# Splitting the final weighted combine of the expert outputs between VectorE, ScalarE and GpSimd

A Trainium2 kernel in raw Bass, reviewed for correctness before it was run.

## The reference

~~~python
import numpy as np
import jax
import jax.numpy as jnp
def _softmax(x, axis=-1):
    return jax.nn.softmax(x, axis=axis)
def _gelu(x):
    return jax.nn.gelu(x, approximate=True)
def _silu(x):
    return jax.nn.silu(x)
def _sigmoid(x):
    return jax.nn.sigmoid(x)
def _layernorm(x, axis=-1, eps=1e-05):
    m = jnp.mean(x, axis=axis, keepdims=True)
    v = jnp.var(x, axis=axis, keepdims=True)
    return (x - m) / jnp.sqrt(v + eps)
def _scatter_add(tgt, idx, src, axis=0):
    return tgt.at[idx].add(src)
def _segment_sum(src, seg, n):
    return jax.ops.segment_sum(src, seg, n)
kernel_name = 'mk_xattn_ffn_d2_seqx_r8_a9daf9'
def setup_inputs(seed: int=0):
    np.random.seed(seed)
    _w = jnp.asarray
    def _rec_inputs():
        import jax
        import jax.numpy as jnp
        _rk = jax.random.key(seed)
        x = 0.5 + 0.2887 * jax.random.normal(jax.random.fold_in(_rk, 1), (4, 256, 256), jnp.float32)
        _lenS = 256 - jax.random.randint(jax.random.fold_in(_rk, 7), (4,), 0, max(1, 256 // 4) + 1, jnp.int32)
        _lenS2 = 256 - jax.random.randint(jax.random.fold_in(_rk, 8), (4,), 0, max(1, 256 // 4) + 1, jnp.int32)
        _ctx_512P = jax.random.normal(jax.random.fold_in(_rk, 11), (4, 16, 64), jnp.float32)
        _ctx_512c = jax.random.dirichlet(jax.random.fold_in(_rk, 511), 0.3 * jnp.ones((16,), jnp.float32), (4, 256))
        _ctx_512t = jnp.einsum('bsk,bkd->bsd', _ctx_512c, _ctx_512P)
        _ctx_512t = _ctx_512t * jax.lax.rsqrt(jnp.mean(jnp.square(_ctx_512t)) + 1e-12) * 0.953939
        ctx_512 = 7.22013e-05 + 1.00017 * (_ctx_512t + 0.3 * jax.random.normal(jax.random.fold_in(_rk, 611), (4, 256, 64), jnp.float32))
        return (x, ctx_512)
    x, ctx_512 = _rec_inputs()
    def _L0_xattn_setup():
        import jax, jax.numpy as jnp
        import numpy as np
        P_ASEM = 0.6
        key = jax.random.key(seed)
        k1, k2, k3 = jax.random.split(key, 3)
        B, N, D = (8, 256, 64)
        x = jax.random.normal(k1, (B, N, D), dtype=jnp.float32)
        adj = jax.random.uniform(k2, (B, N, N), dtype=jnp.float32)
        bound = 1.0 / np.sqrt(2 * D)
        W = jax.random.uniform(k3, (1, 2 * D), dtype=jnp.float32, minval=-bound, maxval=bound)
        b = jnp.zeros((1,), dtype=jnp.float32)
        return {'x': x, 'adj': adj, 'W': W, 'b': b}
    _L0_xattn_all = _L0_xattn_setup()
    _L0_xattn_in = {k: v for k, v in _L0_xattn_all.items() if k in ('W', 'b')}
    del _L0_xattn_all
    def _L0_ffn_setup():
        import jax, jax.numpy as jnp
        import numpy as np
        TOP_K = 2
        key = jax.random.key(seed)
        ks = jax.random.split(key, 6)
        B, S, H, F, E = (1, 256, 256, 176, 8)
        Fs = 2 * F
        std = jnp.float32(0.02)
        return {'hidden_states': jax.random.normal(ks[0], (B, S, H), jnp.float32), 'gate_weight': jax.random.normal(ks[1], (E, H), jnp.float32) * std, 'gate_up_weights': jax.random.normal(ks[2], (E, 2 * F, H), jnp.float32) * std, 'down_weights': jax.random.normal(ks[3], (E, H, F), jnp.float32) * std, 'shared_gate_up': jax.random.normal(ks[4], (2 * Fs, H), jnp.float32) * std, 'shared_down': jax.random.normal(ks[5], (H, Fs), jnp.float32) * std}
    _L0_ffn_all = _L0_ffn_setup()
    _L0_ffn_in = {k: v for k, v in _L0_ffn_all.items() if k in ('gate_weight', 'gate_up_weights', 'down_weights', 'shared_gate_up', 'shared_down')}
    del _L0_ffn_all
    def _L1_xattn_setup():
        import jax, jax.numpy as jnp
        import numpy as np
        B, N, D = (16, 256, 64)
        H = 4
        TOP_K_RATIO = 0.3
        key = jax.random.key(seed)
        k1, k2, k3, k4 = jax.random.split(key, 4)
        h = jax.random.normal(k1, (B, N, D), dtype=jnp.float32)
        adj_raw = jax.random.uniform(k2, (B, N, N), dtype=jnp.float32)
        lim = 1.0 / np.sqrt(D)
        Wq = jax.random.uniform(k3, (D, D), minval=-lim, maxval=lim, dtype=jnp.float32)
        Wk = jax.random.uniform(k4, (D, D), minval=-lim, maxval=lim, dtype=jnp.float32)
        gamma_raw = jnp.float32(-0.85)
        return {'h': h, 'adj_raw': adj_raw, 'Wq': Wq, 'Wk': Wk, 'gamma_raw': gamma_raw}
    _L1_xattn_all = _L1_xattn_setup()
    _L1_xattn_in = {k: v for k, v in _L1_xattn_all.items() if k in ('Wq', 'Wk', 'gamma_raw')}
    del _L1_xattn_all
    def _L1_ffn_setup():
        import jax, jax.numpy as jnp
        import numpy as np
        B, S, H = (2, 256, 256)
        E, K, I = (64, 8, 96)
        def _moe_forward(hidden_states, gate_weight, w_gate, w_up, w_down):
            b, s, h = hidden_states.shape
            x = hidden_states.reshape(-1, h)
            logits = x.astype(jnp.float32) @ gate_weight.astype(jnp.float32).T
            scores = jax.nn.softmax(logits, axis=-1)
            topk_w, topk_idx = jax.lax.top_k(scores, K)
            topk_w = topk_w / jnp.sum(topk_w, axis=-1, keepdims=True)
            flat_ids = topk_idx.reshape(-1)
            expanded = jnp.repeat(x, K, axis=0)
            order = jnp.argsort(flat_ids)
            sorted_tokens = expanded[order]
            group_sizes = jnp.zeros((E,), jnp.int32).at[flat_ids].add(1)
            g = jax.lax.ragged_dot(sorted_tokens, w_gate, group_sizes)
            u = jax.lax.ragged_dot(sorted_tokens, w_up, group_sizes)
            out = jax.lax.ragged_dot(jax.nn.silu(g) * u, w_down, group_sizes)
            inv = jnp.argsort(order)
            outs = out[inv].reshape(-1, K, h)
            y = jnp.sum(outs * topk_w[:, :, None], axis=1)
            return y.reshape(b, s, h)
        key = jax.random.key(seed)
        k0, k1, k2, k3, k4 = jax.random.split(key, 5)
        hidden_states = jax.random.normal(k0, (B, S, H), dtype=jnp.float32)
        gate_weight = jax.random.normal(k1, (E, H), dtype=jnp.float32) * 0.02
        w_gate = jax.random.normal(k2, (E, H, I), dtype=jnp.float32) * 0.02
        w_up = jax.random.normal(k3, (E, H, I), dtype=jnp.float32) * 0.02
        w_down = jax.random.normal(k4, (E, I, H), dtype=jnp.float32) * 0.02
        return {'hidden_states': hidden_states, 'gate_weight': gate_weight, 'w_gate': w_gate, 'w_up': w_up, 'w_down': w_down}
    _L1_ffn_all = _L1_ffn_setup()
    _L1_ffn_in = {k: v for k, v in _L1_ffn_all.items() if k in ('gate_weight', 'w_gate', 'w_up', 'w_down')}
    del _L1_ffn_all
    return {'x': x, 'ctx_512': ctx_512, 'L0_xattn_W': _L0_xattn_in['W'], 'L0_xattn_b': _L0_xattn_in['b'], 'L0_ffn_gate_weight': _L0_ffn_in['gate_weight'], 'L0_ffn_gate_up_weights': _L0_ffn_in['gate_up_weights'], 'L0_ffn_down_weights': _L0_ffn_in['down_weights'], 'L0_ffn_shared_gate_up': _L0_ffn_in['shared_gate_up'], 'L0_ffn_shared_down': _L0_ffn_in['shared_down'], 'L1_xattn_Wq': _L1_xattn_in['Wq'], 'L1_xattn_Wk': _L1_xattn_in['Wk'], 'L1_xattn_gamma_raw': _L1_xattn_in['gamma_raw'], 'L1_ffn_gate_weight': _L1_ffn_in['gate_weight'], 'L1_ffn_w_gate': _L1_ffn_in['w_gate'], 'L1_ffn_w_up': _L1_ffn_in['w_up'], 'L1_ffn_w_down': _L1_ffn_in['w_down']}
def reference(x, ctx_512, L0_xattn_W, L0_xattn_b, L0_ffn_gate_weight, L0_ffn_gate_up_weights, L0_ffn_down_weights, L0_ffn_shared_gate_up, L0_ffn_shared_down, L1_xattn_Wq, L1_xattn_Wk, L1_xattn_gamma_raw, L1_ffn_gate_weight, L1_ffn_w_gate, L1_ffn_w_up, L1_ffn_w_down):
    import jax
    import jax.numpy as jnp
    def _L0_xattn_ref(x, adj, W, b):
        import jax, jax.numpy as jnp
        import numpy as np
        P_ASEM = 0.6
        D = x.shape[-1]
        Wi = W[:, :D]
        Wj = W[:, D:]
        si = jnp.einsum('bnd,d->bn', x, Wi[0])
        sj = jnp.einsum('bnd,d->bn', x, Wj[0])
        xij = jax.nn.sigmoid(si[:, :, None] + sj[:, None, :] + b[0])
        return P_ASEM * xij + (1.0 - P_ASEM) * adj
    def _L0_ffn_ref(hidden_states, gate_weight, gate_up_weights, down_weights, shared_gate_up, shared_down):
        import jax, jax.numpy as jnp
        import numpy as np
        TOP_K = 2
        B, S, H = hidden_states.shape
        E, twoF, _ = gate_up_weights.shape
        F = twoF // 2
        T = B * S
        x = hidden_states.reshape(T, H)
        logits = x @ gate_weight.T
        scores = jax.nn.softmax(logits, axis=-1)
        topk_w, topk_idx = jax.lax.top_k(scores, TOP_K)
        combine = jnp.zeros((T, E), x.dtype).at[jnp.arange(T)[:, None], topk_idx].add(topk_w)
        gu = jnp.einsum('th,efh->tef', x, gate_up_weights)
        act = jax.nn.silu(gu[..., :F]) * gu[..., F:]
        y = jnp.einsum('tef,te,ehf->th', act, combine, down_weights)
        Fs = shared_gate_up.shape[0] // 2
        sgu = x @ shared_gate_up.T
        sact = jax.nn.silu(sgu[:, :Fs]) * sgu[:, Fs:]
        y = y + sact @ shared_down.T
        return y.reshape(B, S, H)
    def _L1_xattn_ref(h, adj_raw, Wq, Wk, gamma_raw):
        import jax, jax.numpy as jnp
        import numpy as np
        B, N, D = (16, 256, 64)
        H = 4
        TOP_K_RATIO = 0.3
        b, n, dm = h.shape
        d = dm // H
        Q = (h @ Wq.T).reshape(b, n, H, d).transpose(0, 2, 1, 3)
        K = (h @ Wk.T).reshape(b, n, H, d).transpose(0, 2, 1, 3)
        sim = jnp.einsum('bhnd,bhmd->bnm', Q, K) / (jnp.sqrt(jnp.float32(d)) * H)
        k = max(1, int(n * TOP_K_RATIO))
        topk_vals = jax.lax.top_k(sim, k)[0]
        threshold = topk_vals[:, :, -1:]
        sparse_mask = (sim >= threshold).astype(sim.dtype)
        A_learned = jax.nn.sigmoid(sim) * sparse_mask
        A_learned = (A_learned + jnp.swapaxes(A_learned, -1, -2)) * 0.5
        gamma = jax.nn.sigmoid(gamma_raw)
        return (1.0 - gamma) * adj_raw + gamma * A_learned
    def _L1_ffn_ref(hidden_states, gate_weight, w_gate, w_up, w_down):
        import jax, jax.numpy as jnp
        import numpy as np
        B, S, H = (2, 256, 256)
        E, K, I = (64, 8, 96)
        def _moe_forward(hidden_states, gate_weight, w_gate, w_up, w_down):
            b, s, h = hidden_states.shape
            x = hidden_states.reshape(-1, h)
            logits = x.astype(jnp.float32) @ gate_weight.astype(jnp.float32).T
            scores = jax.nn.softmax(logits, axis=-1)
            topk_w, topk_idx = jax.lax.top_k(scores, K)
            topk_w = topk_w / jnp.sum(topk_w, axis=-1, keepdims=True)
            flat_ids = topk_idx.reshape(-1)
            expanded = jnp.repeat(x, K, axis=0)
            order = jnp.argsort(flat_ids)
            sorted_tokens = expanded[order]
            group_sizes = jnp.zeros((E,), jnp.int32).at[flat_ids].add(1)
            g = jax.lax.ragged_dot(sorted_tokens, w_gate, group_sizes)
            u = jax.lax.ragged_dot(sorted_tokens, w_up, group_sizes)
            out = jax.lax.ragged_dot(jax.nn.silu(g) * u, w_down, group_sizes)
            inv = jnp.argsort(order)
            outs = out[inv].reshape(-1, K, h)
            y = jnp.sum(outs * topk_w[:, :, None], axis=1)
            return y.reshape(b, s, h)
        return _moe_forward(hidden_states, gate_weight, w_gate, w_up, w_down)
    x = x + _L0_xattn_ref(ctx_512, _layernorm(x, axis=-1), L0_xattn_W, L0_xattn_b)
    x = x + _L0_ffn_ref(_layernorm(x, axis=-1), L0_ffn_gate_weight, L0_ffn_gate_up_weights, L0_ffn_down_weights, L0_ffn_shared_gate_up, L0_ffn_shared_down)
    x = x + _L1_xattn_ref(ctx_512, _layernorm(x, axis=-1), L1_xattn_Wq, L1_xattn_Wk, L1_xattn_gamma_raw)
    x = x + _L1_ffn_ref(_layernorm(x, axis=-1), L1_ffn_gate_weight, L1_ffn_w_gate, L1_ffn_w_up, L1_ffn_w_down)
    return x
_drawn_inputs = setup_inputs
def setup_inputs(seed=0):
    import zlib
    import numpy as np
    out = dict(_drawn_inputs(seed))
    spreads = {}
    factors = {'L0_ffn_gate_weight': 8.0,
     'L0_ffn_gate_up_weights': 8.0,
     'L0_ffn_down_weights': 8.0,
     'L1_ffn_gate_weight': 8.0,
     'L1_ffn_w_gate': 8.0,
     'L1_ffn_w_up': 8.0,
     'L1_ffn_w_down': 8.0,
     'L0_ffn_shared_gate_up': 7.864,
     'L0_ffn_shared_down': 8.0,
     'L1_xattn_Wq': 4.826,
     'L1_xattn_Wk': 4.775}
    for name, (base, spread) in spreads.items():
        noise = np.random.default_rng([zlib.crc32(name.encode()), seed]).standard_normal(out[name].shape)
        drawn = base * np.exp(spread * noise) if base else spread * noise
        out[name] = jnp.asarray(drawn.astype(out[name].dtype))
    for name, factor in factors.items():
        out[name] = (out[name] * factor).astype(out[name].dtype)
    return out
~~~

## The kernel before

This version passed the check below.

Parts that the change does not touch are left out, as marked.

~~~python
from contextlib import ExitStack
import concourse.bass as bass
from concourse import mybir
F32 = mybir.dt.float32
F32R = mybir.dt.float32r
I32 = mybir.dt.int32
ALU = mybir.AluOpType
ACT = mybir.ActivationFunctionType
AX = mybir.AxisListType
P = 128
B, N, H = 4, 256, 256
D = 64
TILES = B * N // P
TPB = N // P
KH = H // P
EPS = 1e-5
P_ASEM = 0.6
E0, F0, FS = 8, 176, 352
Q0 = P // E0
RJ = F0 // Q0
SHARED = [P, P, FS - 2 * P]
NCH = len(SHARED) + RJ
NSH = len(SHARED)
GU = KH * 2 * P
BANKS = 4
AHEAD = 3
HIDS = 5
TOPK = 76
ROUNDS8 = -(-TOPK // 8)
HEADS = 4
SIM_SCALE = 1.0 / ((D // HEADS) ** 0.5 * HEADS)
E1, K1, F1 = 64, 8, 96
CAP = 192
SH = CAP // 2
MORE = -(-(B * N) // CAP)
BIG = float(1 << 20)
RANK_BITS = 10
RING = 4
UN = 2 * RING
NI = E1 // UN
SENT_LEVEL = 16 * TPB
HX = H + K1 + 1
PAIRS = E1 // 2
LOWEST = -3.0e38
ROUNDS = [[0, 0, 1, 1, 1, 1, 1, 1, 1, 1, 0, 0, 1, 1],
          [1, 0, 1, 0, 1, 1, 1, 1, 1, 0, 1, 1, 0, 1],
          [1, 0, 1, 0, 1, 1, 1, 1, 1, 0, 1, 1, 0, 1],
          [1, 0, 1, 0, 1, 1, 1, 1, 1, 0, 2, 1, 0, 0]]
LEARN_AT = [NCH - 1, NCH - 1, NCH - 1, NCH - 2]
assert all(sum(v) == ROUNDS8 for v in ROUNDS)
class Steps:
    def __init__(self, eng, sem, base=0):
        self.eng, self.sem, self.base, self.n = eng, sem, base, 0
    def add(self, ins):
        ins.then_inc(self.sem, 1)
        self.n += 1
    def wait(self):
        self.eng.wait_ge(self.sem, self.base + self.n)
    def link(self, *ins):
        for i in ins:
            self.add(i)
        self.wait()
def build(nc, ctxT_d, xp_d, small_d, qk_d, gu_d, dn_d, w1_d, wd_d, out):
    es = ExitStack()
    with es:
        def sb(name, shape, dt=F32, scope=es):
            return scope.enter_context(nc.sbuf_tensor(name, shape, dt))
        def sem(name):
            return es.enter_context(nc.semaphore(name))
        xs_dram = nc.dram_tensor("slots_in", [E1 * CAP, HX], F32, kind="Internal").ap()
        fill = xs_dram.rearrange("(a p q) h -> a p (q h)", p=P, q=8)
        FILLS = fill.shape[0]
        z_dram = nc.dram_tensor("levels_out", [K1 * B * N, H], F32, kind="Internal").ap()
# ... lines 74 to 121 left out
        AS = sb("AS", [P, 2 * TPB, N])
        A, S = AS[:, 0:TPB, :], AS[:, TPB:2 * TPB, :]
# ... lines 124 to 130 left out
        vt = sb("vt", [P, 2, TPB])
        x3 = sb("x3", [P, TILES, H])
        adj = x3
        xnT = x3[:, :, :].rearrange("p (b k) n -> p b k n", k=KH)
        rows3 = sb("rows3", [P, TILES, HX])
        xn3_all = rows3[:, :, 0:H]
# ... lines 137 to 157 left out
        XS = RING * 4 * HX
# ... lines 159 to 175 left out
        clamp = sb("clamp", [P, TILES, K1])
        w_now = sb("w_now", [P, TILES, K1])
        max_all = sb("max_all", [P, TILES])
        levels = sb("levels", [P, 2 * K1])
# ... lines 180 to 186 left out
        ovf_all = sb("ovf_all", [P, TILES, K1])
        gath = [x1, xn, gath2, sim, sim_t, gath5]
        LATE = len(gath)
        gath += [flat_ring[:, i * TILES * H:(i + 1) * TILES * H].rearrange("p (t h) -> p t h", t=TILES)
                 for i in range(K1 - LATE)]
        cnt64 = sb("cnt64", [P, E1])
# ... lines 193 to 203 left out
        bank = [es.enter_context(nc.psum_tensor(f"bank{i}", [P, 512], F32)) for i in range(8)]
# ... lines 205 to 274 left out
        sends_ready = sem("sends_ready")
        out_done = sem("out_done")
        zeros_ready = sem("zeros_ready")
        zero_fill = sem("zero_fill")
        zero_fill_out = sem("zero_fill_out")
        ld_w1 = [sem(f"ld_w1_{i}") for i in range(RING)]
        ld_xs = [sem(f"ld_xs_{i}") for i in range(RING)]
        st_z = [sem(f"st_z_{i}") for i in range(2)]
        z_row_ready = sem("z_row_ready")
        place_steps = sem("place_steps")
        places_ready = sem("places_ready")
        xs_tr = sem("xs_tr")
        xsT_high = sem("xsT_high")
        xsT_ready = sem("xsT_ready")
        w1_high = sem("w1_high")
        w1_ready = sem("w1_ready")
        gu1_done = sem("gu1_done")
        silu1_ready = sem("silu1_ready")
        hid1_ready = sem("hid1_ready")
        y1_done = sem("y1_done")
        ys_ready = sem("ys_ready")
        wexp_in = sem("wexp_in")
        wexp_ready = sem("wexp_ready")
        count_done = sem("count_done")
        chosen_counted = sem("chosen_counted")
        more_ready = sem("more_ready")
        plan_steps = sem("plan_steps")
        acc_steps = sem("acc_steps")
        pick_steps = sem("pick_steps")
        levels_ready = sem("levels_ready")
        levels_tr = sem("levels_tr")
        level_max_ready = sem("level_max_ready")
        level_row_done = sem("level_row_done")
        stores_ready = sem("stores_ready")
        ld_z = [sem(f"ld_z_{i}") for i in range(K1 - 1)]
        ld_z_last = [sem(f"ld_z_last_{i}") for i in range(4)]
        acc_done = sem("acc_done")
        staged = sem("staged")
        idled = sem("idled")
        sent_more = sem("sent_more")
        block = es.enter_context(nc.Block())
        GU_PARTS = [(0, 3), (3, 7), (7, NCH)]
        def gu_part(c):
            return [i for i, (c0, c1) in enumerate(GU_PARTS) if c0 <= c < c1][0]
        def rows_of(c):
            return SHARED[c] if c < NSH else P
        @block.sync
        def _(sp):
            def dma(dst, src, s):
                return sp.dma_start(dst, src).then_inc(s, 16)
            dma(ctxT[:, :], ctxT_d, ld_ctx)
            for b in range(B):
                dma(x1[:, b * TPB:(b + 1) * TPB, :].rearrange("p t h -> p (t h)"), xp_d[b], ld_x[b])
            for i, (c0, c1) in enumerate(GU_PARTS):
                dma(w_gu[:, c0:c1, :, :, :].rearrange("p c k g f -> p c (k g f)"),
                    gu_d[c0:c1].rearrange("c p f -> p c f"), ld_gu[i])
                if i == 0:
                    dma(w_dn[:, :, :].rearrange("p c h -> p (c h)"), dn_d, ld_dn)
            def load_weights(p, a):
                dma(w1_pair(a), w1_d[bass.ds(p, 1)].rearrange("a q f -> (a q) f"), ld_w1[a])
                dma(wd_sb[:, a, :, :].rearrange("p n h -> p (n h)"),
                    wd_d[bass.ds(p, 1)].rearrange("a f h -> (a f) h"), ld_w1[a])
            sp.wait_ge(zeros_ready, 2)
            for a in range(FILLS):
                dma(fill[a], zeros, zero_fill)
            for a in range(RING):
                load_weights(a, a)
            for a in range(K1):
                dma(z_level[a], zeros[:, 0:TILES * H], zero_fill_out)
            xs_pair = xs_dram.rearrange("(p n q s) h -> p q n (s h)", n=2, q=SH, s=2)
            out_tile = out.rearrange("b (t p) h -> (b t) p h", p=P)
            def one(v, p):
                return v[bass.ds(p, 1)].rearrange("a q n f -> (a q) n f")
            def load_rows(p, a):
                dma(xs_sb[:, a, :, :, :].rearrange("p n s h -> p n (s h)"), one(xs_pair, p), ld_xs[a])
            def experts(r):
                if not isinstance(r, int):
                    for a in range(RING):
                        load_rows(a, a)
                if isinstance(r, int):
                    for p in range(E1 // 2 - RING):
                        sp.wait_ge(y1_done, 2 * p + 2)
                        load_rows(p + RING, p % RING)
                        load_weights(p + RING, p % RING)
                    return
                with sp.Fori(0, NI - 1) as i:
                    for a in range(RING):
                        sp.wait_ge(y1_done, r * E1 + UN * i + 2 * a + 2)
                        load_rows(RING * (i + 1) + a, a)
                        load_weights(RING * (i + 1) + a, a)
            def load_level(lv, lands):
                to = gath[lv][:, :, :].rearrange("p t h -> p (t h)")
                if lv < K1 - 1:
                    dma(to, z_level[lv], lands[lv])
                else:
                    part = TILES * H // 4
                    for n in range(4):
                        dma(to[:, n * part:(n + 1) * part], z_level[lv][:, n * part:(n + 1) * part], ld_z_last[n])
            def load_levels():
                sp.wait_ge(stores_ready, 2)
                for lv in range(K1):
                    need = [sp.value_load(stores[0:1, n, K1 - 1 - lv:K1 - lv], min_val=64, max_val=64 * (PAIRS // 2))
                            for n in range(2)]
                    for n in range(2):
                        sp.wait_ge(st_z[n], need[n])
                    if lv == LATE:
                        sp.wait_ge(y1_done, E1)
                    load_level(lv, ld_z)
            def load_levels_again(r):
                for n in range(2):
                    sp.wait_ge(st_z[n], (r + 1) * 64 * (PAIRS // 2))
                for lv in range(K1):
                    load_level(lv, ld_z)
            def results(r):
                with sp.Fori(0, TILES) as j:
                    sp.wait_ge(acc_done, r * TILES + j + 1)
                    dma(out_tile[bass.ds(j, 1)].rearrange("a p h -> (a p) h"),
                        x3[:, bass.ds(j, 1), :].rearrange("p a h -> p (a h)"), out_done)
            sp.wait_ge(hid_ready, B * NCH)
            sp.wait_ge(sent, 16 * (TILES - TPB) * K1)
            sp.wait_ge(sends_ready, 2)
            for a in range(RING):
                need = [sp.value_load(sends[0:1, n, a:a + 1], min_val=SENT_LEVEL, max_val=SENT_LEVEL * K1 // 2)
                        for n in range(2)]
                for n in range(2):
                    sp.wait_ge(sent_last[n], need[n])
                load_rows(a, a)
            for n in range(2):
                sp.wait_ge(sent_last[n], SENT_LEVEL * K1 // 2)
            experts(0)
            load_levels()
            results(0)
            sp.wait_ge(out_done, 16 * TILES)
            sp.wait_ge(more_ready, 1)
            again = sp.value_load(more[0:1, 0:1], min_val=0, max_val=1)
            with sp.If(again):
                with sp.Fori(1, MORE) as r:
                    sp.wait_ge(y1_done, r * E1)
                    for a in range(RING):
                        load_weights(a, a)
                    sp.wait_ge(sent_more, r * 16 * TILES * K1)
                    experts(r)
                    load_levels_again(r)
                    results(r)
                sp.wait_ge(out_done, MORE * 16 * TILES)
        @block.gpsimd
        def _(pool):
            pool.memset(idle[:, :], 0.0).then_inc(pool_steps, 1)
            pool.memset(neg_half[:, :], -0.5).then_inc(pool_steps, 1)
            pool.memset(ident[:, :], 0.0).then_inc(pool_steps, 1)
            pool.memset(before[:, :], 1.0).then_inc(pool_steps, 1)
            pool.iota(iota64[:, :], pattern=[[1, E1]], base=0, channel_multiplier=0,
                      allow_small_or_imprecise_dtypes=True).then_inc(consts, 1)
            pool.memset(ones[:, :], 1.0).then_inc(consts, 1)
            pool.wait_ge(pool_steps, 4)
            pool.affine_select(out=ident[:, :], in_=ident[:, :], compare_op=ALU.not_equal, fill=1.0, base=0,
                               pattern=[[-1, P]], channel_multiplier=1).then_inc(consts, 1)
            pool.affine_select(out=before[:, :], in_=before[:, :], compare_op=ALU.is_gt, fill=0.0, base=0,
                               pattern=[[1, P]], channel_multiplier=-1).then_inc(consts, 1)
            for h in range(2):
                pool.memset(zeros[:, h * 4 * HX:(h + 1) * 4 * HX], 0.0).then_inc(zeros_ready, 1)
            def rsqrt(i, dst, src):
                pool.wait_ge(var_ready, i + 1)
                pool.tensor_tensor(dst, src, neg_half[:, 0:src.shape[1]], ALU.pow).then_inc(rsq_ready, 1)
            def scaled(g):
                b, c = divmod(g, NCH)
# ... lines 441 to 467 left out
            for b in range(B):
# ... lines 469 to 473 left out
                for c in range(NCH):
# ... lines 475 to 487 left out
                    if b > 1 and c < NSH:
                        send(b - 2, done, done + 2)
                        done += 2
                    elif b > 1 and done < TPB * K1 and c < 13:
                        send(b - 2, done, done + 1)
                        done += 1
# ... lines 494 to 497 left out
                        send(b - 1, done, done + 1)
                        done += 1
            q = B - 1
            rsqrt(4 + 2 * q, sm[:, 0, :], vt[:, 0, :])
            send(q - 1, done, done + 4)
            rsqrt(5 + 2 * q, sm[:, 0, :], vt[:, 1, :])
            send(q - 1, done + 4, TPB * K1)
            pool.wait_ge(slot_ready, B)
            for lv in range(K1):
                if lv >= 2:
                    pool.wait_ge(sent_last[lv % 2], lv // 2 * SENT_LEVEL)
                for t in range(TPB):
                    scatter(q * TPB + t, K1 - 1 - lv, sent_last[lv % 2])
            def idle_step():
                pool.tensor_tensor(idle[:, :], idle[:, :], idle[:, :], ALU.add).then_inc(idled, 1)
                pool.wait_ge(idled, 1)
            def until(s, n, again):
                if again:
                    pool.sem_clear(idled)
                pool.wait_ge(s, n)
                if again:
                    idle_step()
            def scatter_pair(r, i, a):
                again = not isinstance(r, int)
                until(z_row_ready, r * PAIRS + i * RING + a + 1, again)
                for n in range(2):
                    until(ys_ready, r * E1 + i * UN + 2 * a + n + 1, again)
                    for h in range(2):
                        pool.indirect_dma_start(z_dram, bass.IndirectOffsetOnAxis(ap=z_row[:, a, n, h:h + 1], axis=0),
                                                ys_sb[:, a % 2, n, h, :], None, bounds_check=K1 * B * N - 1,
                                                oob_is_err=False).then_inc(st_z[a % 2], 16)
            pool.wait_ge(zero_fill_out, 16 * K1)
            for p in range(PAIRS):
                scatter_pair(0, p // RING, p % RING)
            pool.wait_ge(more_ready, 1)
            again = pool.value_load(more[0:1, 0:1], min_val=0, max_val=1)
            with pool.If(again):
                with pool.Fori(1, MORE) as r:
                    with pool.Fori(0, TILES) as j:
                        pool.sem_clear(idled)
                        pool.wait_ge(staged, 2 * ((r - 1) * TILES + j + 1))
                        idle_step()
                        for k in range(K1):
                            pool.indirect_dma_start(xs_dram, bass.IndirectOffsetOnAxis(ap=slot[:, 0, k:k + 1], axis=0),
                                                    stage[:, 0, :], None, bounds_check=E1 * CAP - 1,
                                                    oob_is_err=False).then_inc(sent_more, 16)
                    with pool.Fori(0, NI) as i:
                        for a in range(RING):
                            scatter_pair(r, i, a)
        @block.tensor
        def _(pe):
            pe.wait_ge(ld_qk, 16)
            pe.wait_ge(ld_ctx, 16)
            for j in range(TILES):
                i = pe.matmul(bank[4][:, j:j + 1], ctxT[:, j * P:(j + 1) * P], w_i, start=True, stop=True)
            i.then_inc(si_done, 1)
            for h in range(2):
                pe.matmul(bank[h][:, :], wj_b, ctxT[:, h * 512:(h + 1) * 512], start=True, stop=True)\
                    .then_inc(z_ready, 1)
            def queries_keys(h):
                if h == 1:
                    pe.wait_ge(qkT_ready, 2)
                for n in (1, 0):
                    pe.matmul(bank[6 if n else 3][0:D, :], wqkT[:, n, :], ctxT[:, h * 512:(h + 1) * 512],
                              start=True, stop=True).then_inc(qk_done, 1)
            def similarity(b):
                pe.wait_ge(qkT_ready, 2 if b == 0 else 4)
                if b == 0:
                    pe.wait_ge(si_ready, 1)
# ... lines 567 to 666 left out
            for g in range(B * NCH):
# ... lines 668 to 671 left out
                if b == 0:
# ... lines 673 to 691 left out
                    if c == 13:
                        pe.wait_ge(combx_ready, 2)
                        pe.wait_ge(combT_ready, 1)
                        for v in range(1, B):
                            turn_comb(v)
                else:
                    if c == 2:
                        turn_A(b - 1)
# ... lines 700 to 720 left out
            def turn_rows(r, i, u):
                a, n = u // 2 % RING, u % 2
                if n == 0:
                    pe.wait_ge(ld_xs[a], (r * NI + i + u // UN + 1) * 16)
                if not (isinstance(r, int) and isinstance(i, int) and r == 0 and i == 0 and u < 2):
                    pe.wait_ge(xsT_ready, r * E1 + i * UN + u - 1)
                for k in range(KH):
# ... lines 728 to 757 left out
            def experts(r):
                later = not isinstance(r, int)
                turn_rows(r, 0, 0)
                if not later:
# ... lines 762 to 793 left out
        def _(act):
            def dma(dst, src, s):
                return act.dma_start(dst, src).then_inc(s, 16)
            dma(qk[:, :], qk_d, ld_qk)
            dma(small[:, :], small_d, ld_small)
            def sigmoid_rows(j):
                act.wait_ge(z_ready, j // 4 + 1)
                act.activation(adj[:, j, :], bank[j // 4][:, j // TPB % 2 * N:(j // TPB % 2 + 1) * N], ACT.Tanh,
                               bias=si[:, j:j + 1], scale=0.5).then_inc(adj_ready, 1)
            def take_qk(i):
                h, n = i // 2, 1 - i % 2
                act.wait_ge(qk_done, i + 1)
                act.copy((kT if n else qT)[:, h * 512:(h + 1) * 512], bank[6 if n else 3][0:D, :])\
                   .then_inc(qkT_ready, 1)
            def take_sim(b):
# ... lines 809 to 851 left out
            def keep_comb(b0, b1):
                n0, n1 = comb_cols(b0), comb_cols(b1)
                act.wait_ge(comb_tr, b1 + 1)
                if b0 == b1:
                    act.copy(combT[:, b0 * N:(b0 + 1) * N], n0).then_inc(combT_ready, 1)
                else:
                    act.copy(combT[:, b0 * N:(b1 + 1) * N], bank[6][:, :]).then_inc(combT_ready, 1)
            def affine2(q, ts=range(TPB)):
# ... lines 860 to 863 left out
            def normal3(q, ts=range(TPB)):
                act.wait_ge(coef3_ready, q + 1)
                for t in ts:
                    j = q * TPB + t
                    act.activation(xn3_all[:, j, :], x3[:, j, :], ACT.Identity, bias=sm[:, 3, t:t + 1],
                                   scale=sm[:, 0, t:t + 1]).then_inc(xn3_ready, 1)
            def keep_xn3T(q):
# ... lines 871 to 876 left out
            for g in range(B * NCH):
# ... lines 878 to 881 left out
                if b == 0:
# ... lines 883 to 908 left out
                    if c == 13:
                        keep_comb(1, 2)
                        keep_comb(3, 3)
                else:
                    if c == 3:
                        affine2(b - 1)
# ... lines 915 to 930 left out
            def take(r, i, u):
                a, n = u // 2 % 2, u % 2
                if n == 0 and not (isinstance(i, int) and isinstance(r, int) and i == 0 and u < 4):
                    act.wait_ge(st_z[a], (r * (PAIRS // 2) + i * (RING // 2) + u // 4) * 64)
                act.wait_ge(y1_done, r * E1 + i * UN + u + 1)
                act.copy(ys_sb[:, a, n, :, :].rearrange("p s h -> p (s h)"), bank[2 + n][0:SH, :])\
                   .then_inc(ys_ready, 1)
            def rows_high(r, i, u):
                n = u % 2
                act.wait_ge(xs_tr, r * E1 + i * UN + u + 1)
                act.copy(xsT_hi[:, n, :, :].rearrange("p k s -> p (k s)"), bank[6 + n][:, 0:KH * CAP])\
                   .then_inc(xsT_high, 1)
            def weights_high(r, i, a):
                act.wait_ge(ld_w1[a % RING], (r * NI + i + a // RING + 1) * 32)
                act.copy(w1_hi[:, a % 2, :], w1_pair(a % RING)).then_inc(w1_high, 1)
            def step(r, i, u, last=False):
                gate(r, i, u)
                if u % 2 == 0 and (u < UN - 2 or not last):
                    weights_high(r, i, u // 2 + 1)
                if not (u == 0 and isinstance(i, int) and i == 0):
                    take(r, i, u - 1)
                if u < UN - 2 or not last:
                    rows_high(r, i, u + 2)
            def experts(r):
                weights_high(r, 0, 0)
                rows_high(r, 0, 0)
                rows_high(r, 0, 1)
                if isinstance(r, int):
                    for v in range(E1):
                        step(r, v // UN, v % UN, v // UN == NI - 1)
                    take(r, NI - 1, UN - 1)
                    return
                for u in range(UN):
                    step(r, 0, u)
                with act.Fori(1, NI - 1) as i:
                    for u in range(UN):
                        step(r, i, u)
                for u in range(UN):
                    step(r, NI - 1, u, True)
                take(r, NI - 1, UN - 1)
            experts(0)
            act.wait_ge(more_ready, 1)
            again = act.value_load(more[0:1, 0:1], min_val=0, max_val=1)
            with act.If(again):
                with act.Fori(1, MORE) as r:
                    experts(r)
        @block.vector
        def _(dve):
            s = Steps(dve, dve_steps)
            def stats(src, j0, j1, st, mv):
                s.link(*[dve.bn_stats(st[:, j, :], src(j)) for j in range(j0, j1)])
                s.link(*[dve.bn_aggr(mv[:, j, :], st[:, j, :]) for j in range(j0, j1)])
            def ask_root(v, var):
                dve.tensor_scalar(v, var, EPS, None, ALU.add).then_inc(var_ready, 1)
            def x1_tile(j):
                return x1[:, j, :]
            share = 1.0 - P_ASEM
            def coefs1(n, j0, j1):
                dve.wait_ge(rsq_ready, n)
                s.link(dve.tensor_scalar(sc[:, j0:j1], rs[:, j0:j1], share, 1.0, ALU.mult, ALU.add),
                       dve.scalar_tensor_tensor(out=of[:, j0:j1], in0=mv[:, j0:j1, 0], scalar=-share,
                                                in1=rs[:, j0:j1], op0=ALU.mult, op1=ALU.mult))
                return dve.tensor_scalar(of[:, j0:j1], of[:, j0:j1], P_ASEM / 2, None, ALU.add)
            def mix1(b):
                dve.wait_ge(adj_ready, TPB * (b + 1))
                v = x1[:, b * TPB:(b + 1) * TPB, :]
                return dve.scalar_tensor_tensor(out=v, in0=adj[:, b * TPB:(b + 1) * TPB, :], scalar=P_ASEM / 2, in1=v,
                                                op0=ALU.mult, op1=ALU.add)
            def coefs_n(n, j0, j1):
                dve.wait_ge(rsq_ready, n)
                return dve.scalar_tensor_tensor(out=of[:, j0:j1], in0=mv[:, j0:j1, 0], scalar=-1.0, in1=rs[:, j0:j1],
                                                op0=ALU.mult, op1=ALU.mult)
            def normal(j):
                dve.tensor_scalar(xn[:, j, :], x1[:, j, :], rs[:, j:j + 1], of[:, j:j + 1],
                                  ALU.mult, ALU.add).then_inc(xn_ready, 1)
            def low_xnT(b):
# ... lines 1007 to 1011 left out
            def topk_round(b, n):
                dve.wait_ge(sim_ready, b + 1)
                src = (lambda t: sim[:, b * TPB + t, :]) if n == 0 else (lambda t: simw[:, t, :])
                s.link(*[dve.max(v8[:, b, t, :], src(t)) for t in range(TPB)])
                if n < ROUNDS8 - 1:
# ... lines 1017 to 1037 left out
            def hidden(g):
                b, c = divmod(g, NCH)
                m = rows_of(c)
                if c < NSH:
                    dve.wait_ge(silu_ready, g + 1)
                    src = silu
                else:
                    dve.wait_ge(scaled_ready, b * RJ + c - NSH + 1)
                    src = silu_c
# ... lines 1047 to 1073 left out
            def mix3(q):
                s.link(dve.tensor_tensor(x3[:, q * TPB:(q + 1) * TPB, :], x2[:, :, :], S[:, :, :], ALU.add))
                stats(lambda t: x3[:, q * TPB + t, :], 0, TPB, st2, mv2)
                ask_root(vt[:, 1, :], mv2[:, :, 1])
            def coefs3(q):
# ... lines 1079 to 1166 left out
            for b in range(B):
                n = 0
                for c in range(NCH):
                    if b > 0 or c >= 2:
                        hidden(b * NCH + c)
                    if b == 0:
# ... lines 1173 to 1179 left out
                        if c == 11:
                            route_out(2, TPB, TILES)
                    else:
                        if c == 1:
                            take_y(b - 1)
                        if c == 2:
                            coefs2(b - 1)
                            dve.sem_inc(coef2_ready, 1)
                            mirror(b - 1)
                        if c == 3:
                            dve.wait_ge(aff2_ready, TPB * b)
                            mix3(b - 1)
                        if c == 5:
                            coefs3(b - 1)
                            dve.sem_inc(coef3_ready, 1)
                        if c == 9:
                            choose(b - 1)
# ... lines 1197 to 1207 left out
            coefs2(q)
            dve.sem_inc(coef2_ready, 1)
            s.link(dve.tensor_scalar(x2[:, 0, :], x2[:, 0, :], sm[:, 1, 0:1], sm[:, 2, 0:1], ALU.mult, ALU.add))
            dve.wait_ge(aff2_ready, TPB * q + 1)
            mix3(q)
            coefs3(q)
            dve.sem_inc(coef3_ready, 1)
            dve.tensor_scalar(xn3_all[:, q * TPB, :], x3[:, q * TPB, :], sm[:, 0, 0:1], sm[:, 3, 0:1],
                              ALU.mult, ALU.add).then_inc(xn3_ready, 1)
            choose(q)
# ... lines 1218 to 1266 left out
            def place_rows(r, i, a):
                first = isinstance(r, int) and isinstance(i, int)
                if not first:
                    dve.sem_clear(place_steps)
# ... lines 1271 to 1288 left out
            def pick(s, j, u):
                if u == 0:
                    s.link(dve.tensor_scalar(exp_j[:, :, :], exp_all[:, bass.ds(j, 1), :], 1.0, None, ALU.mult),
                           dve.tensor_scalar(lg_j[:, :, :], lg_all[:, bass.ds(j, 1), :], 1.0, None, ALU.mult))
                elif u < UN - 1:
                    ks = range(0, 2) if u == 1 else range(u, u + 1)
                    for k in ks:
                        s.add(dve.scalar_tensor_tensor(out=junk[:, k, :], in0=iota64[:, :],
# ... lines 1297 to 1299 left out
                    s.wait()
                else:
                    s.link(dve.scalar_tensor_tensor(out=junk[:, u, :], in0=iota64[:, :],
                                                    scalar=exp_j[:, 0, u:u + 1], in1=lg_j[:, 0, :],
                                                    op0=ALU.is_equal, op1=ALU.mult, accum_out=top_j[:, 0, u:u + 1]))
                    s.link(dve.tensor_scalar(top_all[:, bass.ds(j, 1), :], top_j[:, :, :], 1.0, None, ALU.mult))
            def experts(r):
                first = isinstance(r, int)
                weights_low(r, 0, 0)
                rows_low(r, 0, 0)
                rows_low(r, 0, 1)
                if first:
                    dve.wait_ge(wexp_ready, 1)
                    ps = Steps(dve, pick_steps)
                    for v in range(E1):
                        i, u = divmod(v, UN)
                        hidden1(r, i, u)
                        if v < E1 - 2:
                            if u % 2 == 0:
                                weights_low(r, i, u // 2 + 1)
                            rows_low(r, i, u + 2)
                        if u % 2 == 0:
                            place_rows(r, i, u // 2)
                        pick(ps, i, u)
                    return
                with dve.Fori(0, NI - 1) as i:
                    for u in range(UN):
                        hidden1(r, i, u)
                        if u % 2 == 0:
                            weights_low(r, i, u // 2 + 1)
                            place_rows(r, i, u // 2)
                        rows_low(r, i, u + 2)
                for u in range(UN):
                    hidden1(r, NI - 1, u)
                    if u % 2 == 0:
                        place_rows(r, NI - 1, u // 2)
                    if u < UN - 2:
                        if u % 2 == 0:
                            weights_low(r, NI - 1, u // 2 + 1)
                        rows_low(r, NI - 1, u + 2)
            def combine(r):
                dve.sem_clear(acc_steps)
                steps = Steps(dve, acc_steps)
                for lv in range(K1):
                    last = lv == K1 - 1
                    if not last:
                        dve.wait_ge(ld_z[lv], (r + 1) * 16)
                    for j in range(TILES):
                        if last:
                            dve.wait_ge(ld_z_last[j // 2], (r + 1) * 16)
                        ins = dve.scalar_tensor_tensor(out=x3[:, j, :], in0=gath[lv][:, j, :],
                                                       scalar=w_now[:, j, K1 - 1 - lv:K1 - lv], in1=x3[:, j, :],
                                                       op0=ALU.mult, op1=ALU.add)
                        if last:
                            ins.then_inc(acc_done, 1)
                        else:
                            steps.add(ins)
                    steps.wait()
            experts(0)
            dve.sem_clear(acc_steps)
            ws = Steps(dve, acc_steps)
            ws.link(dve.tensor_reduce(wsum[:, :], top_all[:, :, :], AX.X, ALU.add))
            ws.link(dve.reciprocal(wsum[:, :], wsum[:, :]))
            ws.link(dve.tensor_tensor(top_all[:, :, :], top_all[:, :, :],
                                      wsum[:, :].unsqueeze(2).to_broadcast([P, TILES, K1]), ALU.mult))
            ws.link(dve.tensor_tensor(w_now[:, :, :], valid[:, :, :], top_all[:, :, :], ALU.mult))
            combine(0)
            dve.wait_ge(more_ready, 1)
            again = dve.value_load(more[0:1, 0:1], min_val=0, max_val=1)
            with dve.If(again):
                with dve.Fori(1, MORE) as r:
                    dve.wait_ge(out_done, r * 16 * TILES)
                    dve.memset(cnt[:, :], 0.0)
                    dve.sem_clear(plan_steps)
                    s2 = Steps(dve, plan_steps)
                    s2.link(dve.tensor_scalar(rank_all[:, :, :], rank_all[:, :, :], -float(CAP), None, ALU.add))
                    plan_slots(s2)
                    s2.link(dve.tensor_tensor(w_now[:, :, :], valid[:, :, :], top_all[:, :, :], ALU.mult))
                    s2.link(dve.tensor_scalar(ovf_all[:, :, :], valid[:, :, :], -BIG, BIG, ALU.mult, ALU.add),
                            dve.scalar_tensor_tensor(out=slf_all[:, :, :], in0=exp_all[:, :, :], scalar=float(CAP),
                                                     in1=clamp[:, :, :], op0=ALU.mult, op1=ALU.add))
                    s2.link(dve.tensor_tensor(slf_all[:, :, :], slf_all[:, :, :], ovf_all[:, :, :], ALU.add))
                    with dve.Fori(0, TILES) as j:
                        for n in range(2):
                            dve.wait_ge(sent_last[n], SENT_LEVEL * K1 // 2)
                        dve.tensor_scalar(slot[:, 0:1, :], slf_all[:, bass.ds(j, 1), :], 1.0, None, ALU.mult)\
                           .then_inc(staged, 1)
                        dve.tensor_scalar(stage[:, :, :], rows3[:, bass.ds(j, 1), :], 1.0, None, ALU.mult)\
                           .then_inc(staged, 1)
                        dve.wait_ge(sent_more, ((r - 1) * TILES + j + 1) * 16 * K1)
                        dve.memset(cnt[:, :], 0.0)
                    experts(r)
                    combine(r)
_INS = ['ctx', 'x', 'small', 'qk', 'gate_up0', 'down0', 'gate_up1', 'down1']
def kernel(**inputs):
    import numpy as _np
    import concourse.bacc as _bacc
    from concourse import mybir as _mybir
    from concourse.bass_utils import run_bass_kernel_spmd as _run
    v = {name: _np.asarray(a) for name, a in inputs.items()}
    f32 = _np.float32
    def turned(gate):
# ... lines 1402 to 1406 left out
    W = v['L0_xattn_W']
# ... lines 1408 to 1426 left out
    for name, a in zip(_INS, laid):
        a = _np.ascontiguousarray(a, dtype=f32)
        arrays[f"in_{name}_dram"] = a
        args.append(nc.dram_tensor(f"in_{name}_dram", a.shape, _mybir.dt.from_np(a.dtype), kind="ExternalInput").ap())
    args.append(nc.dram_tensor("out_0_dram", (B, N, H), F32, kind="ExternalOutput").ap())
    build(nc, *args)
    r = _run(nc, [arrays], core_ids=[0])
    return r.results[0]["out_0_dram"]
~~~

## The change

The last stage adds eight gathered levels, each scaled by its routing weight, into `x3`, and VectorE did all of it. The change leaves the first `BY_DVE = 5` tiles of the first pass on VectorE and gives the other three to ScalarE, which scales them in place, and GpSimd, which adds them into `x3`. New semaphores `w_now_ready`, `weighted` and `acc_pool` carry the hand-offs. SyncE stores the early tiles as VectorE finishes them and the rest after GpSimd's last add, and `acc_done` is topped up so the overflow passes keep their counts.

~~~diff
--- before.py
+++ after.py
@@ -35,8 +35,9 @@
 MORE = -(-(B * N) // CAP)
 BIG = float(1 << 20)
 RANK_BITS = 10
 RING = 4
+BY_DVE = 5
 UN = 2 * RING
 NI = E1 // UN
 SENT_LEVEL = 16 * TPB
 HX = H + K1 + 1
@@ -308,8 +309,11 @@
         stores_ready = sem("stores_ready")
         ld_z = [sem(f"ld_z_{i}") for i in range(K1 - 1)]
         ld_z_last = [sem(f"ld_z_last_{i}") for i in range(4)]
         acc_done = sem("acc_done")
+        w_now_ready = sem("w_now_ready")
+        weighted = sem("weighted")
+        acc_pool = sem("acc_pool")
         staged = sem("staged")
         idled = sem("idled")
         sent_more = sem("sent_more")
         block = es.enter_context(nc.Block())
@@ -384,8 +388,15 @@
                 for n in range(2):
                     sp.wait_ge(st_z[n], (r + 1) * 64 * (PAIRS // 2))
                 for lv in range(K1):
                     load_level(lv, ld_z)
+            def results_first():
+                for j in range(TILES):
+                    if j < BY_DVE:
+                        sp.wait_ge(acc_done, j + 1)
+                    elif j == BY_DVE:
+                        sp.wait_ge(acc_pool, K1)
+                    dma(out_tile[j], x3[:, j, :], out_done)
             def results(r):
                 with sp.Fori(0, TILES) as j:
                     sp.wait_ge(acc_done, r * TILES + j + 1)
                     dma(out_tile[bass.ds(j, 1)].rearrange("a p h -> (a p) h"),
@@ -402,9 +413,9 @@
             for n in range(2):
                 sp.wait_ge(sent_last[n], SENT_LEVEL * K1 // 2)
             experts(0)
             load_levels()
-            results(0)
+            results_first()
             sp.wait_ge(out_done, 16 * TILES)
             sp.wait_ge(more_ready, 1)
             again = sp.value_load(more[0:1, 0:1], min_val=0, max_val=1)
             with sp.If(again):
@@ -528,8 +539,16 @@
                                                 oob_is_err=False).then_inc(st_z[a % 2], 16)
             pool.wait_ge(zero_fill_out, 16 * K1)
             for p in range(PAIRS):
                 scatter_pair(0, p // RING, p % RING)
+            for lv in range(K1):
+                pool.wait_ge(weighted, (lv + 1) * (TILES - BY_DVE))
+                if lv > 0:
+                    pool.wait_ge(acc_pool, lv)
+                pool.tensor_tensor(x3[:, BY_DVE:TILES, :].rearrange("p t h -> p (t h)"),
+                                   x3[:, BY_DVE:TILES, :].rearrange("p t h -> p (t h)"),
+                                   gath[lv][:, BY_DVE:TILES, :].rearrange("p t h -> p (t h)"), ALU.add)\
+                    .then_inc(acc_pool, 1)
             pool.wait_ge(more_ready, 1)
             again = pool.value_load(more[0:1, 0:1], min_val=0, max_val=1)
             with pool.If(again):
                 with pool.Fori(1, MORE) as r:
@@ -968,8 +987,18 @@
                 for u in range(UN):
                     step(r, NI - 1, u, True)
                 take(r, NI - 1, UN - 1)
             experts(0)
+            act.wait_ge(w_now_ready, 1)
+            for lv in range(K1):
+                if lv < K1 - 1:
+                    act.wait_ge(ld_z[lv], 16)
+                else:
+                    for n in range(BY_DVE // 2, 4):
+                        act.wait_ge(ld_z_last[n], 16)
+                for j in range(BY_DVE, TILES):
+                    act.mul(gath[lv][:, j, :], gath[lv][:, j, :], w_now[:, j, K1 - 1 - lv:K1 - lv])\
+                       .then_inc(weighted, 1)
             act.wait_ge(more_ready, 1)
             again = act.value_load(more[0:1, 0:1], min_val=0, max_val=1)
             with act.If(again):
                 with act.Fori(1, MORE) as r:
@@ -1337,15 +1366,16 @@
                         if u % 2 == 0:
                             weights_low(r, NI - 1, u // 2 + 1)
                         rows_low(r, NI - 1, u + 2)
             def combine(r):
+                tiles = BY_DVE if isinstance(r, int) else TILES
                 dve.sem_clear(acc_steps)
                 steps = Steps(dve, acc_steps)
                 for lv in range(K1):
                     last = lv == K1 - 1
                     if not last:
                         dve.wait_ge(ld_z[lv], (r + 1) * 16)
-                    for j in range(TILES):
+                    for j in range(tiles):
                         if last:
                             dve.wait_ge(ld_z_last[j // 2], (r + 1) * 16)
                         ins = dve.scalar_tensor_tensor(out=x3[:, j, :], in0=gath[lv][:, j, :],
                                                        scalar=w_now[:, j, K1 - 1 - lv:K1 - lv], in1=x3[:, j, :],
@@ -1362,9 +1392,12 @@
             ws.link(dve.reciprocal(wsum[:, :], wsum[:, :]))
             ws.link(dve.tensor_tensor(top_all[:, :, :], top_all[:, :, :],
                                       wsum[:, :].unsqueeze(2).to_broadcast([P, TILES, K1]), ALU.mult))
             ws.link(dve.tensor_tensor(w_now[:, :, :], valid[:, :, :], top_all[:, :, :], ALU.mult))
+            dve.sem_inc(w_now_ready, 1)
             combine(0)
+            dve.wait_ge(acc_pool, K1)
+            dve.sem_inc(acc_done, TILES - BY_DVE)
             dve.wait_ge(more_ready, 1)
             again = dve.value_load(more[0:1, 0:1], min_val=0, max_val=1)
             with dve.If(again):
                 with dve.Fori(1, MORE) as r:
~~~

## The check

The check is the build for the chip, then a run in the instruction-level simulator with its race detector on. The run must end, and the outputs must be finite and agree with the reference within bounds. The ways it can end:

A. it passes
B. a data race: two accesses to the same memory (SBUF, PSUM or DRAM) that nothing orders, a PSUM bank conflict among them
C. a semaphore race: a wait that different increments can meet, or an increment or clear that is not ordered with a wait and can change what the wait sees
D. deadlock or hang: instructions wait on each other for ever, whether the build finds the cycle, the simulator stops, or the run times out
E. NaN or inf turns up in an output or on the way
F. wrong values: finite, but they differ from the reference by more than the check allows
G. a read of memory that was never written or still holds another tile's data, or an access out of bounds
H. the build refuses the kernel: no space, an operand or instruction that the hardware rules do not allow, or a check of the builder such as low-precision accumulation
I. the chip stops the program with an error

## The review, before the run

**Weights to ScalarE.** `w_now` is written inside `ws.link(...)`, which waits for completion. `dve.sem_inc(w_now_ready, 1)` follows, and ScalarE waits for 1. Safe.

**Loads to ScalarE.** Levels 0 to 6 wait `ld_z[lv]` at 16. The last level is loaded in four parts of 512 elements, two tiles each. Tiles 5 to 7 lie in parts 2 and 3, and `range(BY_DVE // 2, 4)` waits for exactly those. VectorE's tiles 0 to 4 wait parts 0, 0, 1, 1, 2. Safe.

**In-place scaling.** ScalarE writes tiles 5 to 7 of `gath[lv]` while VectorE reads only tiles 0 to 4, so the bytes are disjoint. Levels 6 and 7 cover 4096 elements of `flat_ring`. Their load already waits `y1_done` at `E1`.

**ScalarE to GpSimd.** There are three increments of `weighted` per level, and GpSimd waits `(lv + 1) * 3`. One in-order engine makes these increments. Safe.

**GpSimd on `x3`.** Each add waits `acc_pool >= lv` for the previous one. VectorE's earlier writes to `x3` are ordered through `w_now_ready`, ScalarE and `weighted`. Columns 5 to 7 are disjoint from VectorE's.

**Deadlock.** GpSimd reaches its adds after every scatter, and ScalarE reaches its scaling after its last `take`. SyncE's loads depend on neither new loop. No cycle.

**Reuse in later passes.** SyncE waits `acc_pool` at 8 and then `out_done` at 128 (eight stores of 16) before it reloads anything. `combine(r)` with a loop register returns to all `TILES`. `acc_done` starts those passes at 5 + 3 = 8, as `results(r)` expects.

**Shapes and numerics.** Both flattened operands are `[128, 768]` and contiguous in fp32. The weight slice is `[P, 1]`. Rounding the product before the add is negligible. `act.mul` with a per-partition operand should lower like a scaled activation.

**Least trusted place: the top-up of `acc_done`.** The last level of `combine(0)` issues five instructions that each do `ins.then_inc(acc_done, 1)`. The closing `steps.wait()` counts only instructions given to `steps.add`. All 35 of those come from levels 0 to 6, so it does not wait for the last five.

Next come `dve.wait_ge(acc_pool, K1)` and `dve.sem_inc(acc_done, TILES - BY_DVE)`. The Trainium skill's PSUM page says a sequencer-only instruction waits for earlier engine work to be dispatched, not completed. An increment there is therefore no completion signal.

`acc_pool` does not close the gap. GpSimd's eighth add depends on ScalarE and load parts 2 and 3, never on VectorE's last five instructions. The +3 is therefore unordered with the five +1s.

SyncE waits `acc_done` at 1 to 5 in `results_first`, before its own `acc_pool` wait. With two tiles finished plus the early +3, the count is 5. The wait for tile 4 passes and the store can read `x3[:, 4, :]` before its final add. The same wait can be met by five completions or by two plus the top-up.

In likely timing GpSimd finishes after VectorE, so the values would probably be right. A detector that judges by ordering should still object. Elsewhere the kernel treats VectorE completion as asynchronous, through `Steps.link`. A completion wait on the last five instructions before the top-up, or a top-up ordered after SyncE's waits, would close it. The remaining doubt is whether the detector takes program order on VectorE as ordering the `sem_inc`.

Chances: A 33%, B 5%, C 53%, D 2%, E 1%, F 2%, G 1%, H 3%, I 0%.

Forecast: C

## The result

The version failed with a semaphore race.

~~~text
SemaphoreRace: DVE (I-7800) increments semaphore 218:acc_done from 5 to 8 and is not ordered after SP (I-465)'s wait for it >= 1, which can be met by DVE (I-7789) (incremented it to 1) and also by this update: on hardware the wait may pass after either.
~~~

## The repair

A later version passed the same check. Against the failing version:

~~~diff
--- before.py
+++ after.py
@@ -392,19 +392,19 @@
             def results_first():
                 for j in range(TILES):
                     if j < BY_DVE:
                         sp.wait_ge(acc_done, j + 1)
                     elif j == BY_DVE:
                         sp.wait_ge(acc_pool, K1)
                     dma(out_tile[j], x3[:, j, :], out_done)
             def results(r):
                 with sp.Fori(0, TILES) as j:
-                    sp.wait_ge(acc_done, r * TILES + j + 1)
+                    sp.wait_ge(acc_done, (r - 1) * TILES + BY_DVE + j + 1)
                     dma(out_tile[bass.ds(j, 1)].rearrange("a p h -> (a p) h"),
                         x3[:, bass.ds(j, 1), :].rearrange("p a h -> p (a h)"), out_done)
             sp.wait_ge(hid_ready, B * NCH)
             sp.wait_ge(sent, 16 * (TILES - TPB) * K1)
             sp.wait_ge(sends_ready, 2)
             for a in range(RING):
                 need = [sp.value_load(sends[0:1, n, a:a + 1], min_val=SENT_LEVEL, max_val=SENT_LEVEL * K1 // 2)
                         for n in range(2)]
                 for n in range(2):
@@ -1389,20 +1389,18 @@
             dve.sem_clear(acc_steps)
             ws = Steps(dve, acc_steps)
             ws.link(dve.tensor_reduce(wsum[:, :], top_all[:, :, :], AX.X, ALU.add))
             ws.link(dve.reciprocal(wsum[:, :], wsum[:, :]))
             ws.link(dve.tensor_tensor(top_all[:, :, :], top_all[:, :, :],
                                       wsum[:, :].unsqueeze(2).to_broadcast([P, TILES, K1]), ALU.mult))
             ws.link(dve.tensor_tensor(w_now[:, :, :], valid[:, :, :], top_all[:, :, :], ALU.mult))
             dve.sem_inc(w_now_ready, 1)
             combine(0)
-            dve.wait_ge(acc_pool, K1)
-            dve.sem_inc(acc_done, TILES - BY_DVE)
             dve.wait_ge(more_ready, 1)
             again = dve.value_load(more[0:1, 0:1], min_val=0, max_val=1)
             with dve.If(again):
                 with dve.Fori(1, MORE) as r:
                     dve.wait_ge(out_done, r * 16 * TILES)
                     dve.memset(cnt[:, :], 0.0)
                     dve.sem_clear(plan_steps)
                     s2 = Steps(dve, plan_steps)
                     s2.link(dve.tensor_scalar(rank_all[:, :, :], rank_all[:, :, :], -float(CAP), None, ALU.add))
~~~

## Which parts matter

Each of these was run through the same check:

- only the part of the repair at lines 401 to 401 (from `sp.wait_ge(acc_done, r * TILES + j + 1)`) of the failing version: failed with a semaphore race, as before
- only the part of the repair at lines 1398 to 1399 (from `dve.wait_ge(acc_pool, K1)`) of the failing version: passed the check

## Why

The fault is the pair of lines after `combine(0)`: `dve.wait_ge(acc_pool, K1)` and `dve.sem_inc(acc_done, TILES - BY_DVE)`. The second raises by 3 a semaphore that SyncE is still counting tile by tile, and nothing orders the raise against those waits.

In the last level of `combine(0)`, five `scalar_tensor_tensor` instructions each carry `ins.then_inc(acc_done, 1)`. They are not given to `steps.add`, so the closing `steps.wait()` covers only the 35 adds of levels 0 to 6. The next wait is on `acc_pool`. Its eight increments depend on ScalarE's scaling and on GpSimd's own adds, not on VectorE's last five instructions. The top-up is a semaphore operation with no completion wait on those five in front of it.

SyncE meanwhile runs `sp.wait_ge(acc_done, j + 1)` for tiles 0 to 4 and looks at `acc_pool` only at tile 5. The wait for `>= 1` named in the message is the first of these. The message says I-7789 brought the count to 1, so that is the tile 0 add of the last level. The top-up, I-7800, brought it from 5 to 8 in the simulated order.

If the top-up lands first, the count is already 3. The waits for 1, 2 and 3 then pass with no final add complete. With two adds complete the count is 5, and all five waits pass. That is the "either" of the message. No wait on VectorE shows that SyncE has passed its own waits first.

The part runs decide which repair lines matter. Deleting the two VectorE lines passed the check alone. Changing the wait in `results(r)` alone failed with a semaphore race, as before.

The deletion is a cure of the reported fault. `acc_done` then rises in the first pass only by the five completion increments, all from one engine, and tiles 5 to 7 are guarded by `sp.wait_ge(acc_pool, K1)`. The deleted wait on `acc_pool` is not missed: a later pass starts with `dve.wait_ge(out_done, r * 16 * TILES)`, and the first pass's last three stores come after SyncE's `acc_pool` wait.

The `results(r)` line has nothing to do with the reported race, but it must accompany the deletion. Without the top-up the first pass ends at 5, and pass 1 ends at 13. The old wait asks for 9 to 16. At tile 5 SyncE would wait for 14. VectorE, past `combine(1)`, would stand at the next trip's `out_done` wait, ahead of `combine(2)`. That would hang (not run). The new expression asks for 6 to 13 in pass 1, matching 5 + 8.

That the deletion alone passed suggests the checked inputs never entered the overflow branch. No line shown states this.

The evidence does not settle whether keeping the top-up behind `dve.wait_ge(acc_done, BY_DVE)` would satisfy the detector (not run).

## On a chip

It could do harm: the Trainium skill's PSUM page says a sequencer-only instruction waits only for the dispatch of earlier engine work, so the top-up could let SyncE store a tile of `x3` before its last level is added, giving finite wrong values. This rests on that page and the code; no chip run is shown, and how often the timing would allow it is not known.

## The review in hindsight

The forecast was right, and the deciding step was the observation that `steps.wait()` "does not wait for the last five", followed by the check that `acc_pool` never depends on them. That left the +3 unordered with the five +1s, so that a wait of SyncE can be met by either; the message states it as the top-up not being ordered after that wait.

Two points were weaker. The example stopped at two finished tiles and the store of tile 4. The same arithmetic with none finished gives a count of 3, which already meets the waits for 1, 2 and 3, and the tool named the wait for 1.

"In likely timing GpSimd finishes after VectorE" was stated without numbers. Per level, VectorE has five instructions of 256 elements and GpSimd one of 768, and nothing worked out in the review shows which engine finishes later. If VectorE lags, `acc_pool` is already 8 when its last five are dispatched, and the top-up follows them at once.

The line on later passes was correct for this version: 5 + 3 = 8 matches `results(r)`. It also shows why removing the top-up obliges the change in that wait.

## What to carry to other kernels

When a change moves part of a counted job to another engine, look hard at any bulk `sem_inc` that tops up the old counter: a consumer counting it step by step can take the top-up for the steps. Check that the instructions whose increments come before it have been waited for to completion; program order on the engine is not that. Check too whether anything orders it after the consumer's waits, which is the order that the message here found missing. Giving the new producer its own semaphore and re-basing the later waits avoids the mix, but recount the waits in branches that a passing run may never have entered.
